# Reworking the gate routine's top-k tail and starting each FFN layer earlier around the time-mix phase and the scratch zeroing

A Trainium2 kernel in raw Bass, reviewed for correctness before it was run.

## The reference

~~~python
import numpy as np
import jax
import jax.numpy as jnp
def _softmax(x, axis=-1):
    return jax.nn.softmax(x, axis=axis)
def _gelu(x):
    return jax.nn.gelu(x, approximate=True)
def _silu(x):
    return jax.nn.silu(x)
def _sigmoid(x):
    return jax.nn.sigmoid(x)
def _layernorm(x, axis=-1, eps=1e-05):
    m = jnp.mean(x, axis=axis, keepdims=True)
    v = jnp.var(x, axis=axis, keepdims=True)
    return (x - m) / jnp.sqrt(v + eps)
def _scatter_add(tgt, idx, src, axis=0):
    return tgt.at[idx].add(src)
def _segment_sum(src, seg, n):
    return jax.ops.segment_sum(src, seg, n)
kernel_name = 'mk_macaron_d1_jaxref_r8_4f45bb'
def setup_inputs(seed: int=0):
    np.random.seed(seed)
    _w = jnp.asarray
    def _L0_attn_setup():
        import jax, jax.numpy as jnp
        import numpy as np
        B, T, C = (8, 256, 128)
        NEG_INF = -1e+38
        def wkv(w, u, k, v):
            kt = jnp.swapaxes(k, 0, 1)
            vt = jnp.swapaxes(v, 0, 1)
            Bn, Cn = (k.shape[0], k.shape[2])
            aa = jnp.zeros((Bn, Cn), k.dtype)
            bb = jnp.zeros((Bn, Cn), k.dtype)
            pp = jnp.full((Bn, Cn), NEG_INF, k.dtype)
            def step(carry, kv):
                aa, bb, pp = carry
                kk, vv = kv
                ww = u + kk
                p = jnp.maximum(pp, ww)
                e1 = jnp.exp(pp - p)
                e2 = jnp.exp(ww - p)
                y = (e1 * aa + e2 * vv) / (e1 * bb + e2)
                ww2 = pp + w
                p2 = jnp.maximum(ww2, kk)
                e1 = jnp.exp(ww2 - p2)
                e2 = jnp.exp(kk - p2)
                return ((e1 * aa + e2 * vv, e1 * bb + e2, p2), y)
            _, y = jax.lax.scan(step, (aa, bb, pp), (kt, vt))
            return jnp.swapaxes(y, 0, 1)
        key = jax.random.key(seed)
        ks = jax.random.split(key, 10)
        s = 1.0 / np.sqrt(C)
        return {'x': jax.random.normal(ks[0], (B, T, C), jnp.float32), 'time_decay': jax.random.normal(ks[1], (C,), jnp.float32), 'time_first': jax.random.normal(ks[2], (C,), jnp.float32), 'time_mix_k': jax.random.uniform(ks[3], (1, 1, C), jnp.float32), 'time_mix_v': jax.random.uniform(ks[4], (1, 1, C), jnp.float32), 'time_mix_r': jax.random.uniform(ks[5], (1, 1, C), jnp.float32), 'Wk': jax.random.normal(ks[6], (C, C), jnp.float32) * s, 'Wv': jax.random.normal(ks[7], (C, C), jnp.float32) * s, 'Wr': jax.random.normal(ks[8], (C, C), jnp.float32) * s, 'Wo': jax.random.normal(ks[9], (C, C), jnp.float32) * s}
    _L0_attn_in = _L0_attn_setup()
    def _L0_ffn_setup():
        import jax, jax.numpy as jnp
        import numpy as np
        B, T, DIM, H, DH, TOPK = (4, 256, 128, 8, 64, 3)
        key = jax.random.key(seed)
        ks = jax.random.split(key, 6)
        x = jax.random.normal(ks[0], (B, T, DIM), dtype=jnp.float32)
        sc = 1.0 / np.sqrt(DIM)
        Wq = jax.random.normal(ks[1], (DIM, H * DH), dtype=jnp.float32) * sc
        Wkv = jax.random.normal(ks[2], (DIM, 2 * H * DH), dtype=jnp.float32) * sc
        Ws = jax.random.normal(ks[3], (DIM, H), dtype=jnp.float32) * sc
        Wo = jax.random.normal(ks[4], (H, DH, DIM), dtype=jnp.float32) * (1.0 / np.sqrt(DH))
        bo = jax.random.normal(ks[5], (H, DIM), dtype=jnp.float32) * 0.01
        return {'x': x, 'Wq': Wq, 'Wkv': Wkv, 'Ws': Ws, 'Wo': Wo, 'bo': bo}
    _L0_ffn_in = _L0_ffn_setup()
    _d = {'L0_attn_x': _L0_attn_in['x'], 'L0_attn_time_decay': _L0_attn_in['time_decay'], 'L0_attn_time_first': _L0_attn_in['time_first'], 'L0_attn_time_mix_k': _L0_attn_in['time_mix_k'], 'L0_attn_time_mix_v': _L0_attn_in['time_mix_v'], 'L0_attn_time_mix_r': _L0_attn_in['time_mix_r'], 'L0_attn_Wk': _L0_attn_in['Wk'], 'L0_attn_Wv': _L0_attn_in['Wv'], 'L0_attn_Wr': _L0_attn_in['Wr'], 'L0_attn_Wo': _L0_attn_in['Wo'], 'L0_ffn_Wq': _L0_ffn_in['Wq'], 'L0_ffn_Wkv': _L0_ffn_in['Wkv'], 'L0_ffn_Ws': _L0_ffn_in['Ws'], 'L0_ffn_Wo': _L0_ffn_in['Wo'], 'L0_ffn_bo': _L0_ffn_in['bo']}
    _x0 = _d['L0_attn_x']
    _d['L0_attn_x'] = jax.random.normal(jax.random.fold_in(jax.random.key(seed), 1), (8, 1024, 128), dtype=_x0.dtype)
    del _x0
    return _d
def reference(L0_attn_x, L0_attn_time_decay, L0_attn_time_first, L0_attn_time_mix_k, L0_attn_time_mix_v, L0_attn_time_mix_r, L0_attn_Wk, L0_attn_Wv, L0_attn_Wr, L0_attn_Wo, L0_ffn_Wq, L0_ffn_Wkv, L0_ffn_Ws, L0_ffn_Wo, L0_ffn_bo):
    def _L0_attn_ref(x, time_decay, time_first, time_mix_k, time_mix_v, time_mix_r, Wk, Wv, Wr, Wo):
        import jax, jax.numpy as jnp
        import numpy as np
        B, T, C = (8, 256, 128)
        NEG_INF = -1e+38
        def wkv(w, u, k, v):
            kt = jnp.swapaxes(k, 0, 1)
            vt = jnp.swapaxes(v, 0, 1)
            Bn, Cn = (k.shape[0], k.shape[2])
            aa = jnp.zeros((Bn, Cn), k.dtype)
            bb = jnp.zeros((Bn, Cn), k.dtype)
            pp = jnp.full((Bn, Cn), NEG_INF, k.dtype)
            def step(carry, kv):
                aa, bb, pp = carry
                kk, vv = kv
                ww = u + kk
                p = jnp.maximum(pp, ww)
                e1 = jnp.exp(pp - p)
                e2 = jnp.exp(ww - p)
                y = (e1 * aa + e2 * vv) / (e1 * bb + e2)
                ww2 = pp + w
                p2 = jnp.maximum(ww2, kk)
                e1 = jnp.exp(ww2 - p2)
                e2 = jnp.exp(kk - p2)
                return ((e1 * aa + e2 * vv, e1 * bb + e2, p2), y)
            _, y = jax.lax.scan(step, (aa, bb, pp), (kt, vt))
            return jnp.swapaxes(y, 0, 1)
        xx = jnp.pad(x, ((0, 0), (1, 0), (0, 0)))[:, :-1, :]
        xk = x * time_mix_k + xx * (1.0 - time_mix_k)
        xv = x * time_mix_v + xx * (1.0 - time_mix_v)
        xr = x * time_mix_r + xx * (1.0 - time_mix_r)
        k = jnp.einsum('btc,dc->btd', xk, Wk)
        v = jnp.einsum('btc,dc->btd', xv, Wv)
        r = jnp.einsum('btc,dc->btd', xr, Wr)
        w = -jnp.exp(time_decay)
        rwkv = jax.nn.sigmoid(r) * wkv(w, time_first, k, v)
        return jnp.einsum('btc,dc->btd', rwkv, Wo)
    def _L0_ffn_ref(x, Wq, Wkv, Ws, Wo, bo):
        import jax, jax.numpy as jnp
        import numpy as np
        B, T, DIM, H, DH, TOPK = (4, 256, 128, 8, 64, 3)
        b, t, _ = x.shape
        s = jax.nn.sigmoid(x @ Ws)
        vals, idx = jax.lax.top_k(s, TOPK)
        bi = jnp.arange(b)[:, None, None]
        ti = jnp.arange(t)[None, :, None]
        scores = jnp.zeros_like(s).at[bi, ti, idx].set(vals)
        q = (x @ Wq).reshape(b, t, H, DH).transpose(0, 2, 1, 3)
        kv = (x @ Wkv).reshape(b, t, 2, H, DH).transpose(2, 0, 3, 1, 4)
        k, v = (kv[0], kv[1])
        scale = DH ** (-0.5)
        attn = jax.nn.softmax(jnp.einsum('bhid,bhjd->bhij', q * scale, k), axis=-1)
        out = jnp.einsum('bhij,bhjd->bhid', attn, v)
        proj = jnp.einsum('bhtd,hde->bhte', out, Wo) + bo[None, :, None, :]
        return jnp.einsum('bhte,bth->bte', proj, scores)
    x = L0_attn_x
    x = x + 0.5 * _L0_ffn_ref(_layernorm(x, axis=-1), L0_ffn_Wq, L0_ffn_Wkv, L0_ffn_Ws, L0_ffn_Wo, L0_ffn_bo)
    x = x + _L0_attn_ref(_layernorm(x, axis=-1), L0_attn_time_decay, L0_attn_time_first, L0_attn_time_mix_k, L0_attn_time_mix_v, L0_attn_time_mix_r, L0_attn_Wk, L0_attn_Wv, L0_attn_Wr, L0_attn_Wo)
    x = x + 0.5 * _L0_ffn_ref(_layernorm(x, axis=-1), L0_ffn_Wq, L0_ffn_Wkv, L0_ffn_Ws, L0_ffn_Wo, L0_ffn_bo)
    return x
_drawn_inputs = setup_inputs
def setup_inputs(seed=0):
    import zlib
    import numpy as np
    out = dict(_drawn_inputs(seed))
    spreads = {}
    factors = {'L0_ffn_bo': 4.588}
    for name, (base, spread) in spreads.items():
        noise = np.random.default_rng([zlib.crc32(name.encode()), seed]).standard_normal(out[name].shape)
        drawn = base * np.exp(spread * noise) if base else spread * noise
        out[name] = jnp.asarray(drawn.astype(out[name].dtype))
    for name, factor in factors.items():
        out[name] = (out[name] * factor).astype(out[name].dtype)
    return out
~~~

## The kernel before

This version passed the check below.

Parts that the change does not touch are left out, as marked.

~~~python
from contextlib import ExitStack
import concourse.bass as bass
from concourse import mybir
F32 = mybir.dt.float32
F32R = mybir.dt.float32r
BF16 = mybir.dt.bfloat16
I32 = mybir.dt.int32
U32 = mybir.dt.uint32
ALU = mybir.AluOpType
ACT = mybir.ActivationFunctionType
AX = mybir.AxisListType
P = 128
NB, T, C = 8, 1024, 128
NT = T // P
H, DH, TOPK = 8, 64, 3
NS = (TOPK * T + H * (P - 1)) // P
SLOTS = NS * P
EPS = 1e-5
NEG_INF = -1e38
SCALE = DH ** -0.5
GATE_CHAIN, WKV_CHAIN = 62, 7
WORK = 6336
AHEAD, SCORED, BEHIND = 3, 2, 2
STATS_STEP, LN_STEP, TURN_STEP, LOGIT_STEP, RANK_STEP, KEY_STEP = 4, 8, 8, 9, 15, NS - SCORED
VALUE_TILES = {-3: (0, 1, 2), -2: (3, 4, 5), -1: (6, 7)}
class Chain:
    def __init__(self, eng, sem, start, passed=None):
        self.eng, self.sem, self.start, self.passed, self.n = eng, sem, start, passed, 0
    def done(self, ins):
        self.n += 1
        ins.then_inc(self.sem, 1)
    def wait(self):
        self.eng.wait_ge(self.sem, self.start + self.n)
        if self.passed is not None:
            self.eng.sem_inc(self.passed, 1)
    def link(self, ins):
        self.done(ins)
        self.wait()
class Tile:
    def __init__(self, t, least, half):
        self.t, self.least, self.par, self.same = t, least, least % 2, half
    def live(self):
        return 0 <= self.least < NS
class Step:
    def __init__(self, s, i=None):
        self.s, self.i = s, i
    def tile(self, c):
# ... lines 48 to 63 left out
def build(nc, x_in, time_decay, time_first, mix_k, mix_v, mix_r, rk_w, rv_w, rr_w, ro_w,
          q_w, kv_w, s_w, o_w, o_b, out):
    ctx = ExitStack()
    with ctx:
        def sb(name, shape, dt=F32):
            return ctx.enter_context(nc.sbuf_tensor(name, shape, dt))
        def sem(name):
            return ctx.enter_context(nc.semaphore(name))
        x_slots = nc.dram_tensor("x_slots", (2 * SLOTS, C), F32, kind="Internal").ap()
        y_slots = nc.dram_tensor("y_slots", (2 * SLOTS, C), F32, kind="Internal").ap()
        x = sb("x", [P, NB * T])
        with ExitStack() as early:
            def lent(name, n):
                return early.enter_context(nc.sbuf_tensor(name, [P, n], F32))
# ... lines 78 to 85 left out
        V = sb("V", [P, H, NT, 2, DH], F32R)
# ... lines 87 to 93 left out
        GT = sb("GT", [P, H, C])
# ... lines 95 to 120 left out
        flip = sb("flip", [P, 1])
        slot_f = sb("slot_f", [P, TOPK, NT])
        slot_next = sb("slot_next", [P, TOPK, NT], U32)
        slot_now = sb("slot_now", [P, TOPK, NT], U32)
        gate_next = sb("gate_next", [P, TOPK, NT])
        gate_now = sb("gate_now", [P, TOPK, NT])
        head_next = sb("head_next", [1, 32], I32)
        head_of = sb("head_of", [1, 2 * 32], I32)
        work = sb("work", [P, WORK])
        at = 0
        def take(*shape):
            nonlocal at
            n = 1
            for d in shape:
                n *= d
            names = "abc"[:len(shape)]
            v = work[:, at:at + n]
            at += n
            if len(shape) > 1:
                v = v.rearrange(f"p ({' '.join(names)}) -> p {' '.join(names)}", **dict(zip(names, shape)))
            return v
        probs = take(2, T)
        y_got = take(2, T)
        cmp1 = take(NT, H, H)
        cmp2 = take(NT, H, H)
        small = take(7, NT * H)
        oT = take(2, P)
        xs = take(2, C)
        y_sb = take(2, C)
        assert at <= work.shape[1], at
        at = 0
        wq_raw, wk_raw = take(512), take(512)
        wqT, wkT = take(H, C)[0:DH], take(H, C)[0:DH]
        zeros = take(C)
        rw_raw = take(4, C)
        ones_f, ones_h, iota_f = take(P), take(H, H), take(32 * H // 4 * 4)
        iota_i = iota_f.bitcast(I32)
        assert at <= work.shape[1]
        S = ctx.enter_context(nc.psum_tensor("S", [P, 2, T], F32))
        TP = ctx.enter_context(nc.psum_tensor("TP", [P, T], F32))
        OB = ctx.enter_context(nc.psum_tensor("OB", [P, 512], F32))
        MB = ctx.enter_context(nc.psum_tensor("MB", [P, 512], F32))
        xT_ps, y_ps, gT_ps = MB[:, 0:128], MB[:, 128:256], MB[0:NT * H, 256:384]
        logit_ps, rank_ps, count_ps = MB[:, 384:448], MB[:, 384:448], MB[:, 448:456]
        o_ps = OB[:, 0:2 * P]
        loaded, x_loaded, zeroed, consts, pool_setup = sem("loaded"), sem("x_loaded"), sem("zeroed"), sem("consts"), sem("pool_setup")
        w_turned, w_copied = sem("w_turned"), sem("w_copied")
        g_made, g_copied = sem("g_made"), sem("g_copied")
        cols_made, bias_made = sem("cols_made"), sem("bias_made")
        stats_made, mv_made, rstd_made, xn_made = sem("stats_made"), sem("mv_made"), sem("rstd_made"), sem("xn_made")
        xn_turned, xT_made = sem("xn_turned"), sem("xT_made")
        logits_made, eg_made, eg1_made, sg_made = sem("logits_made"), sem("eg_made"), sem("eg1_made"), sem("sg_made")
        mask_made, rank_made, rank_copied = sem("mask_made"), sem("rank_made"), sem("rank_copied")
# ... lines 174 to 195 left out
        NCONST = 13
        NLOAD = 1 + 6 + 4 + 5
        NDMA = TOPK * NT * 16
        COMBINE = 8
# ... lines 200 to 212 left out
        def _(sp):
# ... lines 214 to 234 left out
            for half in (x_slots[0:SLOTS], x_slots[SLOTS:2 * SLOTS], y_slots[SLOTS:2 * SLOTS]):
                sp.dma_start(half.rearrange("(n p) c -> p n c", p=P),
                             zeros.unsqueeze(1).broadcast_to([P, NS, C])).then_inc(zeroed, 16)
            for b in range(1, NB):
                load_x(b, x_loaded)
            def load(b, f, a):
                first = (b % 2) * SLOTS
                sp.dma_start(xs[:, a.par, :], x_slots[bass.ds(first + a.t * P, P), :]).then_inc(xs_loaded[a.par], 16)
            def load_first_two(b, f):
                sp.wait_ge(scattered, (f + 1) * NDMA)
                for t in range(2):
                    load(b, f, Tile(t, t, 0))
            def run(b, f, more):
                def step(st):
                    a = st.tile(AHEAD + 1)
# ... lines 250 to 255 left out
                    y = st.tile(-BEHIND)
# ... lines 257 to 265 left out
        def _(pool):
# ... lines 267 to 271 left out
            pool.memset(ones_h, 1.0).then_inc(consts, 1)
            pool.memset(flip[:, :], float(SLOTS)).then_inc(consts, 1)
            pool.wait_ge(consts, 6)
            pool.affine_select(out=ident[:, :], in_=ones_f, compare_op=ALU.is_equal, fill=0.0, base=0,
                               pattern=[[-1, P]], channel_multiplier=1).then_inc(consts, 1)
            pool.affine_select(out=tri[:, :], in_=ones[:, :], compare_op=ALU.is_gt, fill=0.0, base=0,
# ... lines 278 to 284 left out
            pool.tensor_copy(tile_no[:, :], iota_i[0:1, H * H:H * H + 32]).then_inc(consts, 1)
            def root(r):
                pool.wait_ge(mv_made, r + 1)
                pool.sem_inc(passed, 1)
                pool.tensor_scalar(rstd[:, 0, :], mv[:, :, 1], EPS, None, ALU.add).then_inc(pow_chain, 1)
                pool.wait_ge(pow_chain, r + 1)
                pool.tensor_tensor(rstd[:, 1, :], rstd[:, 0, :], powr[:, :], ALU.pow).then_inc(rstd_made, 1)
            def gates(b, f):
                ch = Chain(pool, gate_chain, f * GATE_CHAIN, passed)
                low = lower[:, :, :].unsqueeze(1).broadcast_to([P, NT, H, H])
                def total(src, tmp, dst):
                    ch.link(pool.tensor_tensor(tmp[..., 0:4], src[..., 0:4], src[..., 4:8], ALU.add))
                    ch.link(pool.tensor_tensor(tmp[..., 0:2], tmp[..., 0:2], tmp[..., 2:4], ALU.add))
                    ch.link(pool.tensor_tensor(dst, tmp[..., 0:1], tmp[..., 1:2], ALU.add))
                def by_head(i):
                    return small[:, i, :].rearrange("p (n h) -> p n h", h=H)
                c1 = cmp1
                c2 = cmp2
                before, mask, chosen_before, slot, sel, pick, weight = (by_head(i) for i in range(7))
                not_chosen, half, tmp8 = sel, before, cmp1[:, :, 0, :]
                dense_w = dense[:, :].rearrange("p (n h) -> p n h", h=H)
                pool.wait_ge(sg_made, f + 1)
                pool.sem_inc(passed, 1)
                g_of = sg.unsqueeze(2).broadcast_to([P, NT, H, H])
                h_of = sg.unsqueeze(3).broadcast_to([P, NT, H, H])
                ch.link(pool.tensor_tensor(c1, g_of, h_of, ALU.subtract))
                ch.link(pool.tensor_scalar(c2, c1, 0.0, None, ALU.is_equal))
                ch.link(pool.tensor_tensor(c2, c2, low, ALU.mult))
                ch.link(pool.tensor_scalar(c1, c1, 0.0, None, ALU.is_gt))
                ch.link(pool.tensor_tensor(c1, c1, c2, ALU.add))
                total(c1, c2, before.unsqueeze(3))
                ch.link(pool.tensor_scalar(mask, before, float(TOPK), None, ALU.is_lt))
                ch.link(pool.tensor_scalar(half, sg, 0.5, None, ALU.mult))
                pool.tensor_tensor(dense_w, mask, half, ALU.mult).then_inc(dense_made, 1)
                pool.tensor_copy(mask_b[:, :, :], mask).then_inc(mask_made, 1)
                ch.link(pool.tensor_tensor(c1, mask.unsqueeze(2).broadcast_to([P, NT, H, H]), low, ALU.mult))
                total(c1, c2, chosen_before.unsqueeze(3))
                ch.link(pool.tensor_scalar(not_chosen, mask, -float(H), float(H), ALU.mult, ALU.add))
                ch.link(pool.tensor_tensor(chosen_before, chosen_before, not_chosen, ALU.add))
                pool.wait_ge(rank_copied, f + 1)
                pool.sem_inc(passed, 1)
                count = ranks_sb[:, NT * H:].unsqueeze(2).broadcast_to([P, H, H])
                m1, m2 = c1[:, 0], c2[:, 0]
                tiles, first_tile = nh[:, 0], nh[:, 1]
                ch.link(pool.tensor_tensor(m1, count, steps[:, :, :], ALU.subtract))
                ch.link(pool.tensor_scalar(m1, m1, 0.0, None, ALU.is_gt))
                total(m1, m2, tiles.unsqueeze(2))
                ch.link(pool.tensor_tensor(m1, tiles.unsqueeze(1).broadcast_to([P, H, H]), lower[:, :, :], ALU.mult))
                total(m1, m2, first_tile.unsqueeze(2))
                t1 = c1[0:1, 0:4].rearrange("p a b c -> p (a b) c")
                t2 = c2[0:1, 0:4].rearrange("p a b c -> p (a b) c")
                t3 = c2[0:1, 4, 0:4].rearrange("p a b -> p (a b)").unsqueeze(2)
                ch.link(pool.tensor_tensor(t1, tile_no[:, :].unsqueeze(2).broadcast_to([1, 32, H]),
                                           first_tile[0:1].unsqueeze(1).broadcast_to([1, 32, H]), ALU.subtract))
                ch.link(pool.tensor_scalar(t1, t1, 0.0, None, ALU.is_ge))
                total(t1, t2, t3)
                ch.link(pool.tensor_scalar(head_next[:, :].unsqueeze(2), t3, -1.0, None, ALU.add))
                ch.done(pool.tensor_copy(head_of[:, bass.ds((b % 2) * 32, 32)], head_next[:, :]))
                ch.link(pool.tensor_scalar(flip[:, :], flip[:, :], -1.0, float(SLOTS), ALU.mult, ALU.add))
                ch.link(pool.tensor_scalar(first_tile, first_tile, float(P), None, ALU.mult))
                ch.link(pool.tensor_tensor(slot, first_tile.unsqueeze(1).broadcast_to([P, NT, H]),
                                           ranks_sb[:, 0:NT * H].rearrange("p (n h) -> p n h", h=H), ALU.add))
                for j in range(TOPK):
                    ch.link(pool.tensor_scalar(sel, chosen_before, float(j), None, ALU.is_equal))
                    ch.done(pool.tensor_tensor(pick, sel, slot, ALU.mult))
                    ch.link(pool.tensor_tensor(weight, sel, half, ALU.mult))
                    total(pick, tmp8, slot_f[:, j, :].unsqueeze(2))
                    total(weight, tmp8, gate_next[:, j, :].unsqueeze(2))
                assert ch.n == GATE_CHAIN, ch.n
                pool.tensor_scalar(slot_next[:, :, :], slot_f[:, :, :], flip[:, 0:1], None, ALU.add).then_inc(slots_made, 1)
            def prepare(b, f, r):
                root(r)
                gates(b, f)
                pool.wait_ge(slots_made, f + 1)
                pool.sem_inc(passed, 1)
                for j in range(TOPK):
                    for n in range(NT):
                        pool.indirect_dma_start(
                            out=x_slots, out_offset=bass.IndirectOffsetOnAxis(ap=slot_next[:, j, n:n + 1], axis=0),
                            in_=xn[:, n * C:(n + 1) * C], in_offset=None).then_inc(scattered, 16)
            def turn_over(f):
                ch = Chain(pool, add_chain, f * COMBINE)
                ch.done(pool.tensor_copy(slot_now[:, :, :], slot_next[:, :, :]))
                ch.link(pool.tensor_copy(gate_now[:, :, :], gate_next[:, :, :]))
            def gather(f, j):
                for n in range(NT):
                    pool.indirect_dma_start(
                        out=y_got[:, j % 2, n * C:(n + 1) * C], out_offset=None, in_=y_slots,
                        in_offset=bass.IndirectOffsetOnAxis(ap=slot_now[:, j, n:n + 1], axis=0)).then_inc(y_gathered[j], 16)
            def gather_two(f):
                pool.wait_ge(y_stored[0], (f + 1) * (16 * 16))
                pool.wait_ge(y_stored[1], (f + 1) * (15 * 16))
                pool.sem_inc(passed, 1)
                gather(f, 0)
                gather(f, 1)
            def combine(b, f):
                xb = x[:, bass.ds(b * T, T)]
                ch = Chain(pool, add_chain, f * COMBINE + 2, passed)
                pool.wait_ge(b_added, f + 1)
                for j in range(TOPK):
                    y = y_got[:, j % 2, :].rearrange("p (n c) -> p n c", c=C)
                    pool.wait_ge(y_gathered[j], (f + 1) * (NT * 16))
                    g = gate_now[:, j, :].unsqueeze(2).broadcast_to([P, NT, C])
                    ch.link(pool.tensor_tensor(y, y, g, ALU.mult))
                    ch.link(pool.tensor_tensor(xb, xb, y_got[:, j % 2, :], ALU.add))
                    if j + 2 < TOPK:
                        pool.sem_inc(passed, 1)
                        gather(f, j + 2)
                assert ch.n == COMBINE - 2
                pool.sem_inc(ffn_done, 1)
            def ffn(layer):
                f0 = layer * NB
                prepare(0, f0, 2 * layer * NB)
                turn_over(f0)
                def run(b, f, more):
                    if more:
                        prepare(b + 1, f + 1, f + (layer * NB + 1))
                    elif layer == 0:
                        return
                    gather_two(f)
                    combine(b, f)
                    if layer == 1:
                        xb = x[:, bass.ds(b * T, T)]
                        pool.dma_start(out[bass.ds(b, 1)].rearrange("o (n p) c -> p (o n) c", p=P),
                                       xb.rearrange("p (n c) -> p n c", c=C)).then_inc(stored, 16)
                    if more:
                        turn_over(f + 1)
                runs(pool, layer, run)
            pool.wait_ge(zeroed, 48)
            ffn(0)
            def time_mix(b, more):
                if more:
                    root(b + (NB + 1))
                pool.wait_ge(p_scanned, b + 1)
                pool.tensor_tensor(new_w[:, :], k[:, :], pp[:, 1:1 + T], ALU.subtract).then_inc(arg_made_p, 1)
                pool.wait_ge(p_out_made, b + 1)
                pool.tensor_tensor(old_u[:, :], pp[:, 0:T], p_out[:, :], ALU.subtract).then_inc(arg_made_p, 1)
                pool.wait_ge(exp_made, b * 4 + 2)
                pool.tensor_tensor(kv_w_new[:, :], new_w[:, :], v[:, :], ALU.mult).then_inc(kv_made, 1)
                pool.wait_ge(exp_made, b * 4 + 4)
                pool.tensor_tensor(kv_u_new[:, :], new_u[:, :], v[:, :], ALU.mult).then_inc(kv_made, 1)
            root(NB)
            gather_two(NB - 1)
            time_mix(0, True)
            combine(NB - 1, NB - 1)
            with pool.Fori(1, NB - 1) as b:
                time_mix(b, True)
            time_mix(NB - 1, False)
            ffn(1)
        @block.scalar
        def _(act):
            act.wait_ge(w_turned, 1)
            act.activation(wqT.rearrange("p h c -> p (h c)"), S[0:DH, 0, :], ACT.Copy).then_inc(w_copied, 1)
            act.activation(wkT.rearrange("p h c -> p (h c)"), S[0:DH, 1, :], ACT.Copy).then_inc(w_copied, 1)
            act.activation(rw_T[:, :, :].rearrange("p a b -> p (a b)"), TP[:, 0:512], ACT.Copy).then_inc(w_copied, 1)
            act.wait_ge(g_made, 1)
            act.activation(GT[:, :, :].rearrange("p h c -> p (h c)"), S[:, 0, :], ACT.Copy, scale=SCALE).then_inc(g_copied, 1)
            act.wait_ge(loaded, 16 * NLOAD)
            act.activation(cols[:, 5:6], cols[:, 0:1], ACT.Exp).then_inc(cols_made, 1)
            def transpose_out(r):
                act.wait_ge(xn_turned, r + 1)
                act.activation(xT[:, 1:1 + T], TP[:, :], ACT.Copy).then_inc(xT_made, 1)
            def gate_exp(f):
                act.wait_ge(logits_made, f + 1)
                act.activation(eg, logit_ps, ACT.Exp, scale=-1.0).then_inc(eg_made, 1)
            def rank_copy(f):
                act.wait_ge(rank_made, f + 1)
# ... lines 452 to 464 left out
            def run(layer, b, f, more):
                act.wait_ge(slots_made, f + 1)
                act.sem_inc(passed, 1)
                def step(st):
                    a, e, p, y = (st.tile(c) for c in (AHEAD, 1, 0, -BEHIND))
# ... lines 470 to 484 left out
                    if y.live():
# ... lines 486 to 489 left out
                        if more and st.s == LOGIT_STEP:
                            gate_exp(f + 1)
                        if more and st.s == RANK_STEP:
                            rank_copy(f + 1)
# ... lines 494 to 508 left out
                    if st.s in VALUE_TILES:
                        values(f, VALUE_TILES[st.s])
                pipeline(act, step, lambda s: None)
                if more:
                    keys(f + 1, key_heads(NS + BEHIND - 1))
            def ffn(layer):
                f0 = layer * NB
                transpose_out(2 * layer * NB)
                gate_exp(f0)
                rank_copy(f0)
                weights_turned_out(f0)
                keys(f0, range(H))
                runs(act, layer, lambda b, f, more: run(layer, b, f, more))
            ffn(0)
            def front(b):
                act.wait_ge(xn_turned, b + (NB + 1))
                act.activation(xT[:, 1:1 + 512], OB[:, :], ACT.Copy)
                act.activation(xT[:, 513:1 + T], MB[:, :], ACT.Copy).then_inc(xT_made, 1)
            def copy_kvr(b, first):
                act.wait_ge(kvr_made, b * 3 + 1)
                act.activation(k[:, :], S[:, 0, :], ACT.Copy).then_inc(kvr_copied, 1)
                act.wait_ge(kvr_made, b * 3 + 2)
                if not first:
                    act.wait_ge(kv_made, b * 2)
                act.activation(v[:, :], S[:, 1, :], ACT.Copy).then_inc(kvr_copied, 1)
                act.wait_ge(kvr_made, b * 3 + 3)
                if not first:
                    act.wait_ge(div_made, b + 0)
                act.activation(e_r[:, :], TP[:, :], ACT.Exp, scale=-1.0).then_inc(kvr_copied, 1)
            def time_mix(b, more):
                for to, made, n in ((old_w, arg_made, 1), (new_w, arg_made_p, 1), (new_u, arg_made, 2), (old_u, arg_made_p, 2)):
                    act.wait_ge(made, b * 2 + n)
                    act.activation(to[:, :], to[:, :], ACT.Exp).then_inc(exp_made, 1)
                if more:
                    front(b + 1)
                    copy_kvr(b + 1, False)
            front(0)
            copy_kvr(0, True)
            with act.Fori(0, NB - 1) as b:
                time_mix(b, True)
            time_mix(NB - 1, False)
            ffn(1)
        @block.vector
        def _(dve):
            dve.memset(bias[:, :], 0.0).then_inc(bias_made, 1)
            dve.wait_ge(cols_made, 1)
            dve.wait_ge(consts, NCONST)
            dve.tensor_scalar(cols[:, 5:6], cols[:, 5:6], -1.0, None, ALU.mult).then_inc(cols_made, 1)
            dve.wait_ge(cols_made, 2)
            def norm_stats(b, r):
                for n in range(NT):
                    ins = dve.bn_stats(stats[:, n, :], x[:, bass.ds(b * T + n * C, C)])
                ins.then_inc(stats_made, 1)
                dve.wait_ge(stats_made, r + 1)
                dve.sem_inc(passed, 1)
                for n in range(NT):
                    ins = dve.bn_aggr(mv[:, n, :], stats[:, n, :])
                ins.then_inc(mv_made, 1)
            def norm_apply(b, r):
                dve.wait_ge(rstd_made, r + 1)
                for n in range(NT):
                    ins = dve.tensor_scalar(xn[:, n * C:(n + 1) * C], x[:, bass.ds(b * T + n * C, C)],
                                            mv[:, n, 0:1], rstd[:, 1, n:n + 1], ALU.subtract, ALU.mult)
                ins.then_inc(xn_made, 1)
            def gate_scores(f):
                dve.wait_ge(eg_made, f + 1)
                dve.tensor_scalar(eg, eg, 1.0, None, ALU.add).then_inc(eg1_made, 1)
                dve.wait_ge(eg1_made, f + 1)
                dve.reciprocal(sg.rearrange("p n h -> p (n h)"), eg).then_inc(sg_made, 1)
# ... lines 578 to 591 left out
            def run(layer, b, f, more):
                def step(st):
                    o = st.tile(-BEHIND)
# ... lines 595 to 605 left out
                    p = st.tile(0)
# ... lines 607 to 612 left out
                    m = st.tile(SCORED)
                    if m.live():
                        dve.wait_ge(s_made, f * NS + m.t + 1)
                        dve.tensor_reduce(mx[:, m.par:m.par + 1], S[:, m.par, :], AX.X, ALU.max, negate=True).then_inc(max_made, 1)
                    a = st.tile(AHEAD)
                    if a.live():
# ... lines 619 to 621 left out
                    if more and st.s == LOGIT_STEP:
                        gate_scores(f + 1)
                    if more and st.s == RANK_STEP:
                        add_bias(b + 1, f + 1)
                    if st.s in VALUE_TILES:
                        values(f, VALUE_TILES[st.s])
                def between(s):
                    if more and s == STATS_STEP:
                        norm_stats(b + 1, f + (layer * NB + 1))
                    if more and s == LN_STEP:
                        dve.wait_ge(scattered, (f + 1) * NDMA)
                        norm_apply(b + 1, f + (layer * NB + 1))
                pipeline(dve, step, between)
                if more:
                    keys(f + 1, key_heads(NS + BEHIND - 1))
            def ffn(layer):
                norm_stats(0, 2 * layer * NB)
                norm_apply(0, 2 * layer * NB)
                gate_scores(layer * NB)
                add_bias(0, layer * NB)
                keys(layer * NB, range(H))
                dve.wait_ge(x_loaded, 16 * (NB - 1))
                runs(dve, layer, lambda b, f, more: run(layer, b, f, more))
            def mix_weights():
                for i in range(3):
                    now, last = w_now[:, i * C:(i + 1) * C], w_last[:, i * C:(i + 1) * C]
                    dve.tensor_scalar(now, rw_T[:, i, :], cols[:, 2 + i:3 + i], None, ALU.mult).then_inc(mix_made, 1)
                    dve.wait_ge(mix_made, 2 * i + 1)
                    dve.tensor_tensor(last, rw_T[:, i, :], now, ALU.subtract).then_inc(mix_made, 1)
# ... lines 651 to 655 left out
                dve.wait_ge(ro_made, b + 1)
                for i, bank in enumerate((OB, MB)):
                    xb = x[:, bass.ds(b * T + i * 512, 512)]
                    ins = dve.tensor_tensor(xb, bank[:, :], xb, ALU.add)
                ins.then_inc(wkv_done, 1)
            def time_mix(b, first, more):
                if more:
                    norm_stats(b + 1, b + (NB + 1))
                ch = Chain(dve, wkv_chain, b * WKV_CHAIN)
                p_new, p_old = pp[:, 1:1 + T], pp[:, 0:T]
                w, u = cols[:, 5:6], cols[:, 1:2]
                dve.wait_ge(kvr_copied, b * 3 + 1)
                dve.tensor_tensor_scan(p_new, w.broadcast_to([P, T]), k[:, :], NEG_INF, ALU.add, ALU.max).then_inc(p_scanned, 1)
                dve.wait_ge(p_scanned, b + 1)
                dve.scalar_tensor_tensor(out=old_w[:, :], in0=p_old, scalar=w, in1=p_new,
                                         op0=ALU.add, op1=ALU.subtract).then_inc(arg_made, 1)
                dve.scalar_tensor_tensor(out=p_out[:, :], in0=k[:, :], scalar=u, in1=p_old,
                                         op0=ALU.add, op1=ALU.max).then_inc(p_out_made, 1)
                dve.wait_ge(p_out_made, b + 1)
                dve.scalar_tensor_tensor(out=new_u[:, :], in0=k[:, :], scalar=u, in1=p_out[:, :],
                                         op0=ALU.add, op1=ALU.subtract).then_inc(arg_made, 1)
                if not first:
                    add_out(b - 1)
                if more:
                    norm_apply(b + 1, b + (NB + 1))
                dve.wait_ge(exp_made, b * 4 + 2)
                ch.done(dve.tensor_tensor_scan(bb[:, 1:1 + T], old_w[:, :], new_w[:, :], 0.0, ALU.mult, ALU.add))
                dve.wait_ge(kv_made, b * 2 + 1)
                ch.link(dve.tensor_tensor_scan(aa[:, 1:1 + T], old_w[:, :], kv_w_new[:, :], 0.0, ALU.mult, ALU.add))
                dve.wait_ge(exp_made, b * 4 + 4)
                ch.link(dve.tensor_tensor(bb[:, 0:T], old_u[:, :], bb[:, 0:T], ALU.mult))
                ch.done(dve.tensor_tensor(aa[:, 0:T], old_u[:, :], aa[:, 0:T], ALU.mult))
                ch.link(dve.tensor_tensor(den_u[:, :], bb[:, 0:T], new_u[:, :], ALU.add))
                dve.wait_ge(kvr_copied, b * 3 + 3)
                dve.scalar_tensor_tensor(out=p_out[:, :], in0=e_r[:, :], scalar=1.0, in1=den_u[:, :],
                                         op0=ALU.add, op1=ALU.mult).then_inc(div_made, 1)
                dve.wait_ge(kv_made, b * 2 + 2)
                ch.done(dve.tensor_tensor(kv_u_new[:, :], aa[:, 0:T], kv_u_new[:, :], ALU.add))
                dve.wait_ge(div_made, b + 1)
                ch.link(dve.reciprocal(p_out[:, :], p_out[:, :]))
                assert ch.n == WKV_CHAIN, ch.n
                dve.tensor_tensor(rw[:, :], kv_u_new[:, :], p_out[:, :], ALU.mult).then_inc(rw_made, 1)
            dve.wait_ge(cols_made, 2)
            dve.wait_ge(loaded, 16 * NLOAD)
            dve.wait_ge(zeroed, 48)
            dve.wait_ge(g_copied, 1)
            ffn(0)
            dve.wait_ge(ffn_done, NB - 1)
            mix_weights()
            norm_stats(0, NB)
            norm_apply(0, NB)
            time_mix(0, True, True)
            dve.wait_ge(ffn_done, NB)
            with dve.Fori(1, NB - 1) as b:
                time_mix(b, False, True)
            time_mix(NB - 1, False, False)
            add_out(NB - 1)
            ffn(1)
        @block.tensor
        def _(pe):
# ... lines 716 to 726 left out
            ins.then_inc(g_made, 1)
            pe.wait_ge(g_copied, 1)
            pe.wait_ge(bias_made, 1 + NT * 16)
            def turn(r):
                pe.wait_ge(xn_made, r + 1)
                for n in range(NT):
                    ins = pe.transpose(TP[:, n * P:(n + 1) * P], xn[:, n * C:(n + 1) * C], ident[:, :])
                ins.then_inc(xn_turned, 1)
            def xT_tile(n):
                return xT[:, 1 + n * P:1 + (n + 1) * P]
            def logits(f):
                for n in range(NT):
                    ins = pe.matmul(logit_ps[:, n * H:(n + 1) * H], xT_tile(n), ws[:, :], start=True, stop=True)
# ... lines 740 to 766 left out
            def values(f, tiles):
                for n in tiles:
                    if n >= 2:
                        pe.wait_ge(v_lo_made, f * NT + (n - 1))
                    pe.matmul(TP[:, (n % 2) * 512:(n % 2) * 512 + 512], xT_tile(n), wv[:, :],
                              start=True, stop=True).then_inc(v_made, 1)
            def run(layer, b, f, more):
                r = f + (layer * NB + 1)
                pe.wait_ge(slots_made, f + 1)
                pe.sem_inc(passed, 1)
                def step(st):
                    a, q, p, o, y = (st.tile(c) for c in (AHEAD, SCORED, 0, -1, -BEHIND))
                    if p.live():
                        pe.wait_ge(p_made, f * NS + p.t + 1)
                        if more and st.s == TURN_STEP + 1:
                            pe.wait_ge(xT_made, r + 1)
                        if more and st.s == RANK_STEP + 1:
                            pe.wait_ge(b_added, f + 2)
# ... lines 785 to 817 left out
                    if y.live():
                        pe.matmul(y_ps, oT[:, y.par, :], wo[:, bass.ds(in_wo, C)], start=True, stop=True).then_inc(y_made, 1)
                    if a.live():
                        pe.wait_ge(xs_loaded[a.par], (f * (16 - a.par) + a.same + 1) * 16)
# ... lines 822 to 839 left out
                    if more and st.s == TURN_STEP:
                        pe.wait_ge(pT_lo_made, (f * NS + (TURN_STEP + 1)) * 2)
                        turn(r)
                pipeline(pe, step, lambda s: None)
                pe.wait_ge(y_copied, (f + 1) * NS)
            def ffn(layer):
                f0, r0 = layer * NB, 2 * layer * NB
                turn(r0)
                pe.wait_ge(xT_made, r0 + 1)
                logits(f0)
                pe.wait_ge(eg_made, f0 + 1)
                ranks(f0)
                pe.wait_ge(rank_copied, f0 + 1)
                biases(f0)
                pe.wait_ge(b_added, f0 + 1)
                keys(f0, range(H))
                runs(pe, layer, lambda b, f, more: run(layer, b, f, more))
            ffn(0)
            def front(b, first):
                pe.wait_ge(xn_made, b + (NB + 1))
                for n in range(NT):
                    bank = (OB, MB)[n // 4]
                    ins = pe.transpose(bank[:, (n % 4) * P:(n % 4 + 1) * P], xn[:, n * C:(n + 1) * C], ident[:, :])
                ins.then_inc(xn_turned, 1)
                pe.wait_ge(xT_made, b + (NB + 1))
                for i, dst in enumerate((S[:, 0, :], S[:, 1, :], TP[:, :])):
                    if not first:
                        pe.wait_ge(kvr_copied, b * 3 + (i - 2))
                    for c in range(2):
                        pe.matmul(dst[:, c * 512:(c + 1) * 512], w_now[:, i * C:(i + 1) * C],
                                  xT[:, 1 + c * 512:1 + (c + 1) * 512], start=True, stop=False)
                        ins = pe.matmul(dst[:, c * 512:(c + 1) * 512], w_last[:, i * C:(i + 1) * C],
                                        xT[:, c * 512:(c + 1) * 512], start=False, stop=True)
                    ins.then_inc(kvr_made, 1)
            def out_rows(b):
                pe.wait_ge(rw_made, b + 1)
                for n in range(NT):
                    bank = (OB, MB)[n // 4]
                    ins = pe.matmul(bank[:, (n % 4) * C:(n % 4 + 1) * C], rw[:, n * P:(n + 1) * P], rw_T[:, 3, :],
                                    start=True, stop=True)
                ins.then_inc(ro_made, 1)
            pe.wait_ge(mix_made, 9)
            front(0, True)
            with pe.Fori(0, NB - 1) as b:
                front(b + 1, False)
                out_rows(b)
            out_rows(NB - 1)
            pe.wait_ge(wkv_done, NB)
            ffn(1)
_INS = ['L0_attn_x', 'L0_attn_time_decay', 'L0_attn_time_first', 'L0_attn_time_mix_k', 'L0_attn_time_mix_v',
        'L0_attn_time_mix_r', 'L0_attn_Wk', 'L0_attn_Wv', 'L0_attn_Wr', 'L0_attn_Wo', 'L0_ffn_Wq', 'L0_ffn_Wkv',
        'L0_ffn_Ws', 'L0_ffn_Wo', 'L0_ffn_bo']
_OUTS = [((8, 1024, 128), 'float32')]
def kernel(**inputs):
# ... lines 894 to 896 left out
    from concourse.bass_utils import run_bass_kernel_spmd as _run
    nc = _bacc.Bacc("TRN2", target_bir_lowering=False, num_devices=1)
    arrays, args = {}, []
    for name in _INS:
        a = _np.ascontiguousarray(inputs[name])
        arrays[f"in_{name}_dram"] = a
        args.append(nc.dram_tensor(f"in_{name}_dram", a.shape, _mybir.dt.from_np(a.dtype), kind="ExternalInput").ap())
    for i, (shape, dtype) in enumerate(_OUTS):
        dt = _mybir.dt.from_np(_np.dtype(dtype))
        args.append(nc.dram_tensor(f"out_{i}_dram", shape, dt, kind="ExternalOutput").ap())
# ... lines 907 to 911 left out
~~~

## The change

The change shortens the Pool chain that turns gate scores into slots and weights, handling all three choices in one batched pass and issuing the row scatter before the weights are computed. It also moves the layer-norm, transpose, logits and gate scores of the second FFN's first batch into the last time-mix step, so that this work overlaps the WKV arithmetic. The wait for the zero-filled DRAM scratch moves from the start of the first FFN to just before the first scatter.

~~~diff
--- before.py
+++ after.py
@@ -17,9 +17,9 @@
 SLOTS = NS * P
 EPS = 1e-5
 NEG_INF = -1e38
 SCALE = DH ** -0.5
-GATE_CHAIN, WKV_CHAIN = 62, 7
+GATE_CHAIN, WKV_CHAIN = 46, 7
 WORK = 6336
 AHEAD, SCORED, BEHIND = 3, 2, 2
 STATS_STEP, LN_STEP, TURN_STEP, LOGIT_STEP, RANK_STEP, KEY_STEP = 4, 8, 8, 9, 15, NS - SCORED
 VALUE_TILES = {-3: (0, 1, 2), -2: (3, 4, 5), -1: (6, 7)}
@@ -142,9 +142,9 @@
         probs = take(2, T)
         y_got = take(2, T)
         cmp1 = take(NT, H, H)
         cmp2 = take(NT, H, H)
-        small = take(7, NT * H)
+        small = take(5, NT * H)
         oT = take(2, P)
         xs = take(2, C)
         y_sb = take(2, C)
         assert at <= work.shape[1], at
@@ -288,9 +288,9 @@
                 pool.sem_inc(passed, 1)
                 pool.tensor_scalar(rstd[:, 0, :], mv[:, :, 1], EPS, None, ALU.add).then_inc(pow_chain, 1)
                 pool.wait_ge(pow_chain, r + 1)
                 pool.tensor_tensor(rstd[:, 1, :], rstd[:, 0, :], powr[:, :], ALU.pow).then_inc(rstd_made, 1)
-            def gates(b, f):
+            def gates(b, f, first=False):
                 ch = Chain(pool, gate_chain, f * GATE_CHAIN, passed)
                 low = lower[:, :, :].unsqueeze(1).broadcast_to([P, NT, H, H])
                 def total(src, tmp, dst):
                     ch.link(pool.tensor_tensor(tmp[..., 0:4], src[..., 0:4], src[..., 4:8], ALU.add))
@@ -299,10 +299,12 @@
                 def by_head(i):
                     return small[:, i, :].rearrange("p (n h) -> p n h", h=H)
                 c1 = cmp1
                 c2 = cmp2
-                before, mask, chosen_before, slot, sel, pick, weight = (by_head(i) for i in range(7))
-                not_chosen, half, tmp8 = sel, before, cmp1[:, :, 0, :]
+                before, mask, chosen_before, slot, not_chosen = (by_head(i) for i in range(5))
+                half = before
+                sel, pick, tmp = (c.rearrange("p a b c -> p (a b c)")[:, at:at + TOPK * NT * H]
+                                  .rearrange("p (j n h) -> p j n h", j=TOPK, n=NT) for c, at in ((cmp1, 0), (cmp1, 256), (cmp2, 0)))
                 dense_w = dense[:, :].rearrange("p (n h) -> p n h", h=H)
                 pool.wait_ge(sg_made, f + 1)
                 pool.sem_inc(passed, 1)
                 g_of = sg.unsqueeze(2).broadcast_to([P, NT, H, H])
@@ -344,25 +346,30 @@
                 ch.link(pool.tensor_scalar(first_tile, first_tile, float(P), None, ALU.mult))
                 ch.link(pool.tensor_tensor(slot, first_tile.unsqueeze(1).broadcast_to([P, NT, H]),
                                            ranks_sb[:, 0:NT * H].rearrange("p (n h) -> p n h", h=H), ALU.add))
                 for j in range(TOPK):
-                    ch.link(pool.tensor_scalar(sel, chosen_before, float(j), None, ALU.is_equal))
-                    ch.done(pool.tensor_tensor(pick, sel, slot, ALU.mult))
-                    ch.link(pool.tensor_tensor(weight, sel, half, ALU.mult))
-                    total(pick, tmp8, slot_f[:, j, :].unsqueeze(2))
-                    total(weight, tmp8, gate_next[:, j, :].unsqueeze(2))
-                assert ch.n == GATE_CHAIN, ch.n
+                    ins = pool.tensor_scalar(sel[:, j], chosen_before, float(j), None, ALU.is_equal)
+                    if j < TOPK - 1:
+                        ch.done(ins)
+                    else:
+                        ch.link(ins)
+                each = [P, TOPK, NT, H]
+                ch.link(pool.tensor_tensor(pick, sel, slot.unsqueeze(1).broadcast_to(each), ALU.mult))
+                total(pick, tmp, slot_f[:, :, :].unsqueeze(3))
                 pool.tensor_scalar(slot_next[:, :, :], slot_f[:, :, :], flip[:, 0:1], None, ALU.add).then_inc(slots_made, 1)
-            def prepare(b, f, r):
-                root(r)
-                gates(b, f)
                 pool.wait_ge(slots_made, f + 1)
                 pool.sem_inc(passed, 1)
+                if first:
+                    pool.wait_ge(zeroed, 48)
+                    pool.sem_inc(passed, 1)
                 for j in range(TOPK):
                     for n in range(NT):
                         pool.indirect_dma_start(
                             out=x_slots, out_offset=bass.IndirectOffsetOnAxis(ap=slot_next[:, j, n:n + 1], axis=0),
                             in_=xn[:, n * C:(n + 1) * C], in_offset=None).then_inc(scattered, 16)
+                ch.link(pool.tensor_tensor(pick, sel, half.unsqueeze(1).broadcast_to(each), ALU.mult))
+                total(pick, tmp, gate_next[:, :, :].unsqueeze(3))
+                assert ch.n == GATE_CHAIN, ch.n
             def turn_over(f):
                 ch = Chain(pool, add_chain, f * COMBINE)
                 ch.done(pool.tensor_copy(slot_now[:, :, :], slot_next[:, :, :]))
                 ch.link(pool.tensor_copy(gate_now[:, :, :], gate_next[:, :, :]))
@@ -393,13 +400,16 @@
                 assert ch.n == COMBINE - 2
                 pool.sem_inc(ffn_done, 1)
             def ffn(layer):
                 f0 = layer * NB
-                prepare(0, f0, 2 * layer * NB)
+                if layer == 0:
+                    root(0)
+                gates(0, f0, layer == 0)
                 turn_over(f0)
                 def run(b, f, more):
                     if more:
-                        prepare(b + 1, f + 1, f + (layer * NB + 1))
+                        root(f + (layer * NB + 1))
+                        gates(b + 1, f + 1)
                     elif layer == 0:
                         return
                     gather_two(f)
                     combine(b, f)
@@ -409,13 +419,12 @@
                                        xb.rearrange("p (n c) -> p n c", c=C)).then_inc(stored, 16)
                     if more:
                         turn_over(f + 1)
                 runs(pool, layer, run)
-            pool.wait_ge(zeroed, 48)
+            pool.wait_ge(g_copied, 1)
             ffn(0)
-            def time_mix(b, more):
-                if more:
-                    root(b + (NB + 1))
+            def time_mix(b):
+                root(b + (NB + 1))
                 pool.wait_ge(p_scanned, b + 1)
                 pool.tensor_tensor(new_w[:, :], k[:, :], pp[:, 1:1 + T], ALU.subtract).then_inc(arg_made_p, 1)
                 pool.wait_ge(p_out_made, b + 1)
                 pool.tensor_tensor(old_u[:, :], pp[:, 0:T], p_out[:, :], ALU.subtract).then_inc(arg_made_p, 1)
@@ -424,13 +433,13 @@
                 pool.wait_ge(exp_made, b * 4 + 4)
                 pool.tensor_tensor(kv_u_new[:, :], new_u[:, :], v[:, :], ALU.mult).then_inc(kv_made, 1)
             root(NB)
             gather_two(NB - 1)
-            time_mix(0, True)
+            time_mix(0)
             combine(NB - 1, NB - 1)
             with pool.Fori(1, NB - 1) as b:
-                time_mix(b, True)
-            time_mix(NB - 1, False)
+                time_mix(b)
+            time_mix(NB - 1)
             ffn(1)
         @block.scalar
         def _(act):
             act.wait_ge(w_turned, 1)
@@ -512,10 +521,11 @@
                 if more:
                     keys(f + 1, key_heads(NS + BEHIND - 1))
             def ffn(layer):
                 f0 = layer * NB
-                transpose_out(2 * layer * NB)
-                gate_exp(f0)
+                if layer == 0:
+                    transpose_out(0)
+                    gate_exp(0)
                 rank_copy(f0)
                 weights_turned_out(f0)
                 keys(f0, range(H))
                 runs(act, layer, lambda b, f, more: run(layer, b, f, more))
@@ -538,11 +548,13 @@
             def time_mix(b, more):
                 for to, made, n in ((old_w, arg_made, 1), (new_w, arg_made_p, 1), (new_u, arg_made, 2), (old_u, arg_made_p, 2)):
                     act.wait_ge(made, b * 2 + n)
                     act.activation(to[:, :], to[:, :], ACT.Exp).then_inc(exp_made, 1)
+                front(b + 1)
                 if more:
-                    front(b + 1)
                     copy_kvr(b + 1, False)
+                else:
+                    gate_exp(NB)
             front(0)
             copy_kvr(0, True)
             with act.Fori(0, NB - 1) as b:
                 time_mix(b, True)
@@ -634,11 +646,12 @@
                 pipeline(dve, step, between)
                 if more:
                     keys(f + 1, key_heads(NS + BEHIND - 1))
             def ffn(layer):
-                norm_stats(0, 2 * layer * NB)
-                norm_apply(0, 2 * layer * NB)
-                gate_scores(layer * NB)
+                if layer == 0:
+                    norm_stats(0, 0)
+                    norm_apply(0, 0)
+                    gate_scores(0)
                 add_bias(0, layer * NB)
                 keys(layer * NB, range(H))
                 dve.wait_ge(x_loaded, 16 * (NB - 1))
                 runs(dve, layer, lambda b, f, more: run(layer, b, f, more))
@@ -658,10 +671,10 @@
                     xb = x[:, bass.ds(b * T + i * 512, 512)]
                     ins = dve.tensor_tensor(xb, bank[:, :], xb, ALU.add)
                 ins.then_inc(wkv_done, 1)
             def time_mix(b, first, more):
-                if more:
-                    norm_stats(b + 1, b + (NB + 1))
+                after = b + 1 if more else 0
+                norm_stats(after, b + (NB + 1))
                 ch = Chain(dve, wkv_chain, b * WKV_CHAIN)
                 p_new, p_old = pp[:, 1:1 + T], pp[:, 0:T]
                 w, u = cols[:, 5:6], cols[:, 1:2]
                 dve.wait_ge(kvr_copied, b * 3 + 1)
@@ -675,10 +688,9 @@
                 dve.scalar_tensor_tensor(out=new_u[:, :], in0=k[:, :], scalar=u, in1=p_out[:, :],
                                          op0=ALU.add, op1=ALU.subtract).then_inc(arg_made, 1)
                 if not first:
                     add_out(b - 1)
-                if more:
-                    norm_apply(b + 1, b + (NB + 1))
+                norm_apply(after, b + (NB + 1))
                 dve.wait_ge(exp_made, b * 4 + 2)
                 ch.done(dve.tensor_tensor_scan(bb[:, 1:1 + T], old_w[:, :], new_w[:, :], 0.0, ALU.mult, ALU.add))
                 dve.wait_ge(kv_made, b * 2 + 1)
                 ch.link(dve.tensor_tensor_scan(aa[:, 1:1 + T], old_w[:, :], kv_w_new[:, :], 0.0, ALU.mult, ALU.add))
@@ -691,14 +703,15 @@
                                          op0=ALU.add, op1=ALU.mult).then_inc(div_made, 1)
                 dve.wait_ge(kv_made, b * 2 + 2)
                 ch.done(dve.tensor_tensor(kv_u_new[:, :], aa[:, 0:T], kv_u_new[:, :], ALU.add))
                 dve.wait_ge(div_made, b + 1)
+                if not more:
+                    gate_scores(NB)
                 ch.link(dve.reciprocal(p_out[:, :], p_out[:, :]))
                 assert ch.n == WKV_CHAIN, ch.n
                 dve.tensor_tensor(rw[:, :], kv_u_new[:, :], p_out[:, :], ALU.mult).then_inc(rw_made, 1)
             dve.wait_ge(cols_made, 2)
             dve.wait_ge(loaded, 16 * NLOAD)
-            dve.wait_ge(zeroed, 48)
             dve.wait_ge(g_copied, 1)
             ffn(0)
             dve.wait_ge(ffn_done, NB - 1)
             mix_weights()
@@ -843,26 +856,29 @@
                 pipeline(pe, step, lambda s: None)
                 pe.wait_ge(y_copied, (f + 1) * NS)
             def ffn(layer):
                 f0, r0 = layer * NB, 2 * layer * NB
-                turn(r0)
-                pe.wait_ge(xT_made, r0 + 1)
-                logits(f0)
-                pe.wait_ge(eg_made, f0 + 1)
+                if layer == 0:
+                    turn(r0)
+                    pe.wait_ge(xT_made, r0 + 1)
+                    logits(f0)
+                    pe.wait_ge(eg_made, f0 + 1)
                 ranks(f0)
                 pe.wait_ge(rank_copied, f0 + 1)
                 biases(f0)
                 pe.wait_ge(b_added, f0 + 1)
                 keys(f0, range(H))
                 runs(pe, layer, lambda b, f, more: run(layer, b, f, more))
             ffn(0)
-            def front(b, first):
+            def turn_apart(b):
                 pe.wait_ge(xn_made, b + (NB + 1))
                 for n in range(NT):
                     bank = (OB, MB)[n // 4]
                     ins = pe.transpose(bank[:, (n % 4) * P:(n % 4 + 1) * P], xn[:, n * C:(n + 1) * C], ident[:, :])
                 ins.then_inc(xn_turned, 1)
                 pe.wait_ge(xT_made, b + (NB + 1))
+            def front(b, first):
+                turn_apart(b)
                 for i, dst in enumerate((S[:, 0, :], S[:, 1, :], TP[:, :])):
                     if not first:
                         pe.wait_ge(kvr_copied, b * 3 + (i - 2))
                     for c in range(2):
@@ -882,8 +898,11 @@
             front(0, True)
             with pe.Fori(0, NB - 1) as b:
                 front(b + 1, False)
                 out_rows(b)
+            turn_apart(NB)
+            logits(NB)
+            pe.wait_ge(eg_made, NB + 1)
             out_rows(NB - 1)
             pe.wait_ge(wkv_done, NB)
             ffn(1)
 _INS = ['L0_attn_x', 'L0_attn_time_decay', 'L0_attn_time_first', 'L0_attn_time_mix_k', 'L0_attn_time_mix_v',
~~~

## The check

The check is the build for the chip, then a run in the instruction-level simulator with its race detector on. The run must end, and the outputs must be finite and agree with the reference within bounds. The ways it can end:

A. it passes
B. a data race: two accesses to the same memory (SBUF, PSUM or DRAM) that nothing orders, a PSUM bank conflict among them
C. a semaphore race: a wait that different increments can meet, or an increment or clear that is not ordered with a wait and can change what the wait sees
D. deadlock or hang: instructions wait on each other for ever, whether the build finds the cycle, the simulator stops, or the run times out
E. NaN or inf turns up in an output or on the way
F. wrong values: finite, but they differ from the reference by more than the check allows
G. a read of memory that was never written or still holds another tile's data, or an access out of bounds
H. the build refuses the kernel: no space, an operand or instruction that the hardware rules do not allow, or a check of the builder such as low-precision accumulation
I. the chip stops the program with an error

## The review, before the run

**Chain count.** The untouched part of `gates` makes 35 increments: five compares plus `total` (8), `mask` and `half` (10), `chosen_before` (16), tiles and `first_tile` (25), the `t1`/`t3` group with `head_next` and `head_of` (32), then `flip`, `first_tile` and `slot` (35). The old tail added 27, giving 62. The new tail adds 3 + 1 + 3 + 1 + 3 = 11, giving 46. This matches `GATE_CHAIN`, so the per-`f` start values and the assert hold.

**Scratch aliasing in the tail.** `sel` is cmp1 columns 0..192, `pick` is cmp1 256..448 and `tmp` is cmp2 0..192, so they are disjoint. Earlier views `t1`, `t2` and `t3` are read only by linked operations before `sel` is written. `not_chosen` now has its own slice, and `half` keeps `before`. `pick` is rewritten after the scatter, but its first `total` has been waited on. The scatter reads only `slot_next` and `xn`, which the weight pass does not touch. The operands [P, 3, 8, 8] have three free dims, as the earlier [P, 8, 8, 8] ones did.

**`gate_next`.** The last `total` is linked before `turn_over` copies it.

**Work layout.** With `small` at 5, `y_sb` ends at 6208 of 6336. Setup views end at 4160, below `oT` at 5440. `zeros` is 3072..3200, inside `y_got[1]`.

**Later `zeroed` wait.** Before the wait, Pool writes cmp1 from 4096 up, cmp2, `small` and its separate tensors, none over `zeros`. Every scatter follows `pool.wait_ge(zeroed, 48)`. The SP loads wait for `scattered`, and the gathers follow on Pool. DVE loses its `zeroed` wait, but none of its visible writes overlaps `zeros`. Batch 0 of `x` is covered by `loaded`. `g_copied` is incremented once and does not depend on Pool's later work.

**Norm indices.** The last time mix uses r = 7 + 9 = 16. Pool's `root(16)`, the DVE stats and apply, PE `turn_apart(8)` and ACT `front(8)` all wait for 17. Layer 1 then skips its own r = 16 step and continues at 17, so no index is skipped or repeated.

**Data for r = 16.** `x` batch 0 is complete because `add_out(0)` ran in `time_mix(1)`, with many DVE waits since. `xn` is free because `kvr_copied` 22 follows the transposes in PE's `front(7)`. `xT` is free because `xn_turned` 17 follows the `front(7)` matmuls in PE order.

**PSUM OB/MB.** `turn_apart(8)` waits for `xn_made` 17, which DVE reaches after `add_out(6)` has read both banks. `logits(8)` writes MB 384:448 after `xT_made` 17, hence after ACT's copies. `pe.wait_ge(eg_made, NB + 1)` holds `out_rows(7)` until ACT has read the logits. `ranks(8)` comes after `pe.wait_ge(wkv_done, NB)`.

**Deadlock at the seam.** DVE does stats 16, Pool does `root(16)` before its arguments, and DVE applies before it waits for exponentials. ACT finishes four exponentials, then `front(8)`, then `gate_exp(8)`. PE needs only `xn_made`, `xT_made` and `eg_made` there. DVE's `gate_scores(NB)` waits for `eg_made` 9, and none of its predecessors needs `rw_made` 8. No cycle exists.

**Shared time-mix storage.** Key and value writes still come after PE's `wkv_done` wait, so the lent buffers are not overwritten early. `gate_scores` touches only `eg` and `sg`, and the wkv chain still counts 7.

**Early gates(0, 8).** `dense` and `mask_b` were last read in layer 0. `sg_made` 9 follows `xn_made` 17. The scatter waits on `rank_copied` 9, which comes after `wkv_done`.

The least trusted place is the early `gate_exp(NB)`/`gate_scores(NB)` pair. The storage of `eg` and `sg` is in lines not shown, and an overlap with a live time-mix buffer would be a race, a read of another tile's data or wrong values. Nothing visible suggests one.

Chances: A 0.80, B 0.08, C 0.02, D 0.03, E 0.01, F 0.03, G 0.01, H 0.015, I 0.005.

Forecast: A.

## The result

The version passed the check.

## Which parts matter

Each of these was run through the same check:

- the change without its part at lines 303 to 397 (from `before, mask, chosen_before, slot, sel, pick, weight = (by_head(i) for`) of the kernel before: was refused by the build ("IndexError: index 5 for dimension 1 is out of range [0, 5) for [128, 5, 64]. Note bass does not support negative indexing. /   line 357, in prepare: gates(b, f) /   line 303, in gates: before, mask, chosen_before, slot, sel, pick, weight = (by_head(i) for i in range(7))")
- the change without its part at lines 847 to 886 (from `turn(r0)`) of the kernel before: deadlocked ("DeadlockException: Deadlock detected! / simulate(): machine quiescent with 61 timeline(s) still parked — deadlock: /   core 0 I-13497: parked on DeviceAcquire { device: Engine { engine: PE, component: WAIT_STAGE }, role: OTHER, parts: DeviceParts { mask: 65535, mode: 0 } }")

## Why

The version passed the full check with the race detector on. Three places carried most of the risk: the seam into layer 1, the batched tail of `gates`, and the later `zeroed` wait.

**The seam.** DVE's `gate_scores(NB)` now stands in the last `time_mix`, ahead of the product that raises `rw_made` to 8. It waits for `eg_made` 9. ACT gives that in `gate_exp(NB)`, after `front(8)`, which waits for `xn_turned` 17. PE supplies both inputs early: `turn_apart(NB)` and `logits(NB)` stand before `out_rows(NB - 1)`, the first PE step that needs `rw_made` 8.

The run without the PE part (lines 847 to 886 of the kernel before) deadlocked. In that variant PE reaches `out_rows(NB - 1)` first and waits for `rw_made` 8. The transpose that would give `xn_turned` 17 stands later, in `ffn(1)`. ACT waits at `front(8)` for that transpose. DVE waits in `gate_scores(NB)` for ACT, with the increment of `rw_made` later in its own code. The message names only a PE wait stage; the loop itself comes from reading the code.

**OB and MB at the seam.** `turn_apart(8)` waits for `xn_made` 17. DVE reaches that after `add_out(6)` has read both banks, since `norm_apply` follows `add_out` in `time_mix`. `logits(8)` writes MB columns 384 to 448 only after `xT_made` 17, so after ACT's copies. `out_rows(7)` follows `pe.wait_ge(eg_made, NB + 1)`. By the values alone, `rw_made` 8 already comes after DVE has seen `eg_made` 9, so that wait repeats an order that exists. A version without it was not run.

**The norm index.** `root`, stats, apply, turn and front all run r = 16 once in the last time mix, and layer 1 goes on at 17. The `if layer == 0` guards keep r = 16 from being run again.

**The gate tail.** The untouched part makes 35 increments and the tail 3 + 1 + 3 + 1 + 3 = 11, which gives 46. A wrong constant would trip `assert ch.n == GATE_CHAIN, ch.n` at build (not run). `sel` takes cmp1 columns 0 to 192, `pick` 256 to 448, and `tmp` cmp2 0 to 192. `pick` is rewritten for the weights only after a linked `total` has read it. The scatter reads `slot_next` and `xn`, which the weight pass leaves alone, and the last `total` is linked before `turn_over` copies `gate_next`.

The run without the gate part was refused with "index 5 for dimension 1 is out of range". So the smaller `small` needs the new views, and the build catches that mismatch.

**Zeroing.** Three DMAs add 16 each, and the first scatter follows `pool.wait_ge(zeroed, 48)`. SP's tile loads wait for `scattered`, and Pool's gathers come later still. The source `zeros` sits at columns 3072 to 3200 of `work`, inside `y_got[1]`; in the code shown, `y_got` is written by those gathers and by the in-place multiply in `combine` that follows them. Without the `if first` wait, nothing in the code shown would order the zero fill of `x_slots` before the scatter's writes to it (not run).

**Not settled.** No run isolates the move of the `zeroed` wait, the dropped DVE wait, or Pool's new `pool.wait_ge(g_copied, 1)`. Pool's `root(0)` waits for `mv_made` 1, which DVE gives after its own `g_copied` wait, so the new wait looks redundant in the code shown. The storage of `eg` and `sg` is in lines left out; the pass shows only that no race or wrong value came of it.

## On a chip

The pass says nothing about whether the earlier start saves time on a chip, and nothing shown measures that. The zero-to-scatter order rests on the full count of 48, which fits the rule in the Trainium skill, "DMA: Bandwidth & Descriptors", that only the full increment means the data has landed. No chip run is shown.

## The review in hindsight

The forecast was right. The step that decided it was the walk along the seam: "PE needs only `xn_made`, `xT_made` and `eg_made` there", together with "none of its predecessors needs `rw_made` 8". The run without the PE part shows how much hangs on that order, since it deadlocked once the transposes and logits again stood behind `out_rows(NB - 1)`.

The count of 46 and the column ranges in `cmp1` and `cmp2` also held.

There are two small gaps. "Setup views end at 4160, below `oT` at 5440" passes over the tail of `iota_f`, at 3904 to 4160, which shares 64 columns with `cmp1` from 4096. The code closes it: Pool's `gates` waits for `sg_made`, and DVE's `gate_scores`, which raises it, comes after `dve.wait_ge(consts, NCONST)`. The review also says that `pe.wait_ge(eg_made, NB + 1)` holds `out_rows(7)`, without noting that `rw_made` 8 gives the same order. The doubt over `eg` and `sg` was fair, as their storage is not printed.

## What to carry to other kernels

When work moves ahead of a phase boundary on one engine, list each wait it brings and check that no supplier has, ahead of its increment, a wait on something that the first engine gives only after the moved work. Here the same change without its PE part deadlocked, because DVE then waited for work that PE reached only after DVE's own later increment. When a scratch buffer shrinks, recount its views together with the chain constants; here the build refused the mismatch between the smaller buffer and the old views.
